# Gated Toeplitz convolution with a routed and shared expert feed-forward layer

A Trainium2 kernel in raw Bass, and a series of changes to it. Each change is traced through the code, then its result is given.

The kernel splits 16 batch items into four groups and walks numbered slots; `due` tells in which slot each engine does a step of a group. For each `s` from 0 to 31 the tensor engine runs one Toeplitz convolution unit of two heads into PSUM, the vector engine multiplies it into `terms`, and the Pool engine adds term rows for the later groups. `turn_r` sums and transposes `terms` through the two `tp` banks for the residual, then a second normalisation, router logits, a scatter to experts and the shared and routed feed-forward uses follow. For the gate and up products, tokens and weights are split into a rounded high half and a low half, and three matmuls replace one. Counting semaphores order the engines: each wait names the count that the increments of the work it needs add up to.

## The inputs

The reference program's inputs, by name, type and shape:

~~~text
x: float32 [16, 128, 256]
ctx_2048: float32 [16, 128, 256]
g_xattn: float32 [1]
g_ffn: float32 [1]
L0_xattn_ssm_kernel: float32 [16, 256]
L0_xattn_D: float32 [16]
L0_ffn_Wg: float32 [256, 8]
L0_ffn_W1: float32 [8, 256, 352]
L0_ffn_W3: float32 [8, 256, 352]
L0_ffn_W2: float32 [8, 352, 256]
L0_ffn_sw1: float32 [256, 352]
L0_ffn_sw3: float32 [256, 352]
L0_ffn_sw2: float32 [352, 256]
~~~

## The kernel

This version passes the check below. Parts that the changes do not touch are left out, as marked.

~~~python
from contextlib import ExitStack
import concourse.bass as bass
from concourse import mybir
F32 = mybir.dt.float32
F32R = mybir.dt.float32r
I32 = mybir.dt.int32
ALU = mybir.AluOpType
ACT = mybir.ActivationFunctionType
AX_X = mybir.AxisListType.X
P = 128
B, CH, L = 16, 128, 256
DH = 8
H = CH // DH
BLK = L // P
NG = 4
GB = B // NG
PL = BLK * GB
NPL = 36
KVH = NPL * PL
QPL = 12
CW = QPL * PL
E, HID, CAP = 8, 352, B * CH // 8
KPAD = L + P - 1
HC = (0, 128, HID - 128)
AGAIN = 2 * 128 - HC[2]
GUW, DW = 2 * 2 * HID, 3 * L
ROW = L + 2
HP = 3 * 128
SHW = 2 * 2 * HP
EPS = 1e-5
UNITS = H // 2
ROUNDED = (4, 5, 6, 7, 8, 10, 12, 14)
DOWN_SPLITS = [("shared", 4)] + [("expert", blk) for blk in ROUNDED if blk >= 8]
CONV = NG * UNITS
THREE_BANKS = 15
XRING, BRING = 4, 4
OUT_OF_RANGE = 4096.0
SPLIT_HIGH, SPLIT_SLOT = 9, 10
SETS = 5
SGS = 3
ROUTER_SLOT = 6
KVQ = 4 * KVH
KVRING = 5
REST_SLOT = 21
TERMS = 8
TURNS, TURNS_BEHIND = 22, 13
FULL_TERMS = 2
HEADS = 24
TROW = HEADS * 64
EXPERT_SPLIT_SLOT = CONV + 12
DOWN_SLOTS = {CONV + 5: 4, EXPERT_SPLIT_SLOT + 1: 8}
DOWN_LOW_SLOTS = {CONV + 5: 4, EXPERT_SPLIT_SLOT + 2: 8}
STEPS = {
    "ln1_stats": 1, "ln1_scale": 2, "ln1_apply": 2, "turn_q": 5,
    "turn_r0": 1, "turn_r1": 2, "residual0": 2, "residual1": 3, "ln2_stats": 3, "ln2_scale": 4, "ln2_apply": 5,
    "turn_xT": 6, "tokens_low": 7, "logits": 10, "exp": 10, "places": 12, "gate": 12, "scatter": 12,
}
FIRST_STEPS = {"ln2_stats": 3, "ln2_scale": 3, "ln2_apply": 4, "turn_xT": 7, "tokens_low": 7}
THIRD_STEPS = {"ln2_apply": 4, "turn_xT": 5, "tokens_low": 6, "logits": 8, "exp": 8, "places": 10, "gate": 10, "scatter": 10}
SECOND_STEPS = {"scatter": 13}
OWN_STEPS = (FIRST_STEPS, SECOND_STEPS, THIRD_STEPS)
LAST_STEPS = {
    "turn_r0": 1, "turn_r1": 1, "residual0": 2, "residual1": 2, "ln2_stats": 2, "ln2_scale": 2, "ln2_apply": 2,
    "turn_xT": 4, "tokens_low": 5, "logits": 7, "exp": 7, "gate": 8, "places": 9, "scatter": 9,
}
SCATTER_REST = {24: 0, CONV: 1}
POOL_SUMS = [("ln1", g) for g in range(1, NG)]
PREPARING = ("ln1_stats", "ln1_scale", "ln1_apply", "turn_q")
def due(step, s):
    if step in PREPARING:
        g, late = divmod(s - STEPS[step], UNITS)
        return g + 1 if late == 0 and 0 < g + 1 < NG else -1
    if s == CONV + LAST_STEPS[step]:
        return NG - 1
    for g, own in enumerate(OWN_STEPS):
        if s == UNITS * (g + 1) + own.get(step, STEPS[step]):
            return g
    return -1
def kv_due(s):
    g, i = divmod(s, UNITS)
    return (g + 1, i // 2) if i % 2 == 0 and g + 1 < NG else (-1, 0)
def unit(s):
    g, i = divmod(s, UNITS)
    return g, (i + 4 * (g % 2)) % UNITS
def z_place(s):
    return s % 3 if s < THREE_BANKS else (s - THREE_BANKS) % 2
def z_before(s):
    return max((k for k in range(s) if z_place(k) == z_place(s)), default=-1)
def quarter(g, i):
    return (i + 2 * (g % 2)) % 4
def first_head(g, u):
    return 2 * u + 8 * (g % 2)
def terms_of(g):
    return TERMS if g < FULL_TERMS else TERMS // 4 if g == NG - 1 else TERMS // 2
def shared_uses():
    first = {8 * g + 16 + i - 2 * (g == 2): ("gu", 2 * g + i, 2) for g in range(NG - 1) for i in range(2)}
    rest = []
    for g in range(2):
        m, n = 2 * g, 2 * g + 1
        rest += [("gu", m, 0), ("gu", m, 1), ("gu", n, 0), ("y", m, 0), ("gu", n, 1), ("y", n, 0)]
    rest[-3:] = [("gu", 3, 1), ("y", 2, 0)]
    rest += [("gu", 4, 0), ("y", 3, 0), ("gu", 6, 2), ("gu", 7, 2), ("gu", 4, 1), ("gu", 5, 0), ("gu", 5, 1), ("y", 4, 0),
             ("gu", 6, 0), ("gu", 6, 1), ("y", 5, 0), ("gu", 7, 0), ("gu", 7, 1), ("y", 6, 0), ("y", 7, 0)]
    at, s = {}, min(first)
    while rest or s <= max(first):
        if s in first:
            at[s] = first[s]
        elif s >= REST_SLOT:
            at[s] = rest.pop(0)
        s += 1
    return at
SHARED_AT = shared_uses()
SLOTS = max(SHARED_AT) + 1
XE_SLOT = SLOTS - 2
def expert_uses():
    uses = []
    for n in range(8, 16):
        uses += [("gu", n, 0), ("gu", n, 1)]
        if n > 8:
            uses += [("y", n - 1, 0)]
        uses += [("gu", n, 2)]
    return uses + [("y", 15, 0)]
FU = [SHARED_AT[s] for s in sorted(SHARED_AT)]
SHARED_USES = len(FU)
WIDE_USES = sum(s < CONV + 2 for s in SHARED_AT)
FU += expert_uses()
FU_AT = {use: n for n, use in enumerate(FU)}
GU_SEQ = [use for use in FU if use[0] == "gu"]
GU_NUM = {use: n for n, use in enumerate(GU_SEQ)}
SPLIT_SEQ = [use for use in GU_SEQ if use[1] in ROUNDED]
SPLIT_NUM = {use: n for n, use in enumerate(SPLIT_SEQ)}
def use_ahead(n):
    k = max((m for m in range(n) if FU[m][0] == "gu"), default=-1)
    return FU[k] if k >= 0 and FU[k] in SPLIT_NUM and all(FU[m][0] != "gu" for m in range(k + 1, n)) and n == k + 1 else None
def down_number(blk):
    return 0 if blk < 8 else DOWN_SPLITS.index(("expert", blk))
def gu_last(blk):
    return max(FU_AT[("gu", blk, c)] for c in range(3))
# ... lines 139 to 147 left out
TP = transposing_uses()
TP_AT = {use: n for n, use in enumerate(TP)}
BY_ACT = {"q": True, "xT": False, "xe": False, "r": False, "logits": False, "pos": False}
def build(nc, x, ctxt, kpad, skip_d, g_x, g_f, wg, w1, w3, w2, sw1, sw3, sw2, out):
    xd = nc.dram_tensor("xd_scratch", (E * CAP, ROW), F32, kind="Internal").ap()
    kskip = nc.dram_tensor("kskip_scratch", (H, KPAD), F32, kind="Internal").ap()
    out_rows = out.rearrange("b c l -> (b c) l")
    with ExitStack() as ctx:
        def sb(name, shape, dt=F32):
            return ctx.enter_context(nc.sbuf_tensor(name, shape, dt))
        def sem(name):
            return ctx.enter_context(nc.semaphore(name))
        x_sb = sb("x_sb", [P, B, L])
        with ExitStack() as convolving:
            ct = convolving.enter_context(nc.sbuf_tensor("ct", [P, 2, H * CW], F32))
            toep = convolving.enter_context(nc.sbuf_tensor("toep", [P, H, L], F32))
# ... lines 164 to 176 left out
        with ExitStack() as early:
            qr = early.enter_context(nc.sbuf_tensor("qr", [P, 2, H * QPL * PL], F32))
# ... lines 179 to 237 left out
        z = [ctx.enter_context(nc.psum_tensor(f"z{i}", [P, 2, 512], F32)) for i in range(2)]
        fbz = ctx.enter_context(nc.psum_tensor("fbz", [P, 2, 512], F32))
        fb = [fbz[:, i, :] for i in range(2)]
        z_banks = [*z, fbz]
        tp = [ctx.enter_context(nc.psum_tensor(f"tp{i}", [P, 512], F32)) for i in range(2)]
# ... lines 243 to 252 left out
        anti_turned = sem("anti_turned")
        diag_added = sem("diag_added")
        xn_dve = sem("xn_dve")
        small_in = sem("small_in")
        gates_in = sem("gates_in")
        gates_copied = sem("gates_copied")
        shared_gu_in = sem("shared_gu_in")
        shared_down_in = sem("shared_down_in")
        gu_in = [sem(f"gu_in{i}") for i in range(SETS)]
        down_in = [sem(f"down_in{i}") for i in range(SETS)]
        router_placed = sem("router_placed")
        lg_copied = sem("lg_copied")
        w_high = sem("w_high")
        w_low_dve = sem("w_low_dve")
        w_low_pool = sem("w_low_pool")
        xd_zeroed = sem("xd_zeroed")
        pool_consts = sem("pool_consts")
        dve_consts = sem("dve_consts")
        tanh_done = sem("tanh_done")
        skip_added = sem("skip_added")
        skip_stored = sem("skip_stored")
        kv_pool = sem("kv_pool")
        kv_dve = sem("kv_dve")
        kv_square = sem("kv_square")
        stats_done = sem("stats_done")
        rstd_done = sem("rstd_done")
        xn_done = sem("xn_done")
        xrow_done = sem("xrow_done")
        xrow_dve = sem("xrow_dve")
        q_done = sem("q_done")
        z_ready = sem("z_ready")
        prods = sem("prods")
        folded = sem("folded")
        expert_memory = sem("expert_memory")
        tp_ready = sem("tp_ready")
        tp_free_act = sem("tp_free_act")
        tp_free_dve = sem("tp_free_dve")
        f_ready = sem("f_ready")
        silu_done = sem("silu_done")
        x_high = sem("x_high")
        f_free = sem("f_free")
        hidden_high = sem("hidden_high")
        hidden_low = sem("hidden_low")
        down_high = sem("down_high")
        down_low = sem("down_low")
        shifted = sem("shifted")
# ... lines 299 to 310 left out
        stored = [sem(f"stored{i}") for i in range(2)]
        def view(t, off, dims, parts=P):
            a = t[:]
            row = a.ap[0][0]
            return bass.AP(a.tensor, a.offset + off, [[row, parts], *dims])
        def tp_wait(eng, n):
            if n >= 2:
                by_act = BY_ACT[TP[n - 2][0]]
                count = sum(BY_ACT[TP[k][0]] == by_act for k in range(n - 1))
                eng.wait_ge(tp_free_act if by_act else tp_free_dve, count)
# ... lines 321 to 329 left out
        def last_bank(t):
            return f_bank(len(FU) - 1 + t)[0]
        def plain(ap):
            return ap.bitcast(F32)
        def turned_high(eng, n):
            eng.wait_ge(x_high, sum(use[0] in ("xT", "xe") for use in TP[:n + 1]))
        def rows(blk, c):
            return HID - 256 if blk >= 8 and c == 2 else P
        def hidden(blk, c):
            return hL[:, blk % 4, :] if c == 2 else hT[:, blk % 2, c, :]
        def hidden_free(eng, blk, c):
            before = blk - (4 if c == 2 else 2)
            if before in ROUNDED:
                eng.wait_ge(hidden_low, SPLIT_NUM[("gu", before, c)] + 1)
            elif before >= 0:
                eng.wait_ge(f_ready, FU_AT[("y", before, 0)] + 1)
        def rounded_hidden(blk, c, low):
            return hid_tail[:, blk % 4, low, :] if c == 2 else hid_head[:, blk % 2, c, low, :]
        def rounded_down(blk, low, first=0, n=DW):
            return down_parts[:, down_number(blk) % 2, low, first:first + n]
        def raw_down(blk):
            return shared_down[:, :] if blk < 8 else down_set[(blk - 8) % SETS]
        def halves_ready(eng, blk):
            eng.wait_ge(hidden_low, 1 + max(SPLIT_NUM[("gu", blk, c)] for c in range(3)))
        norms = [("ln1", 0)]
        for s in range(SLOTS):
            norms += [(what, due(what + "_stats", s)) for what in ("ln1", "ln2") if due(what + "_stats", s) >= 0]
        NORM_AT = {what: n for n, what in enumerate(norms)}
        def norm_read(eng, n):
            what, g = norms[n]
            eng.wait_ge(xn_done if what == "ln1" else xrow_done, g + 1)
            if n == 0:
                eng.wait_ge(xn_dve, 1)
        def load_rows(sp, e):
            if e == 0:
                for i in range(2):
                    sp.wait_ge(scattered[i], 16 * B // 2)
            if e >= XRING:
                sp.wait_ge(tp_ready, TP_AT[("xe", e - XRING, 0)] + 1)
                sp.wait_ge(tok_done, e - XRING + 1)
                sp.wait_ge(f_free, FU_AT[("y", 8 + e - XRING, 0)] + 1)
            sp.dma_start(xe[:, e % XRING, :, :],
                         xd[e * CAP:(e + 1) * CAP, :].rearrange("(t p) n -> p t n", p=P)).then_inc(xe_in[e % XRING], 16)
        def kv_planes(g, i, o, a, dims_kv, dims_ct):
            return (view(kv, (4 * g + i) % KVRING * KVQ + o, [[KVH, 4], *dims_kv]),
                    view(ct, (g % 2) * H * CW + 4 * quarter(g, i) * CW + a, [[CW, 4], *dims_ct]))
        def kv_products(eng, g, i, first, done):
            n = 4 - first
            dst, left = kv_planes(g, i, 64 * first, 0, [[64, n], [1, 64]], [[0, n], [1, 64]])
            _, right = kv_planes(g, i, 0, PL * first, [], [[PL, n], [1, 64]])
            eng.tensor_tensor(dst, left, right, ALU.mult)
            dst, left = kv_planes(g, i, 256, 0, [[1, 32]], [[1, 32]])
            _, right = kv_planes(g, i, 0, 32, [], [[1, 32]])
            eng.tensor_tensor(dst, left, right, ALU.mult).then_inc(done, 1)
        def kv_place_free(eng, g, i):
            eng.wait_ge(ctx_in[g], 16)
            if 4 * g + i >= KVRING:
                eng.wait_ge(z_ready, 2 * (4 * g + i - KVRING) + 2)
# ... lines 388 to 391 left out
            def mul(row, col, zo, qo, td, zd, qd):
                return eng.tensor_tensor(view(terms, t0 + row * TROW + col, [[64, 2], *td]),
                                         view(src, zo, [[512, 2], *zd]),
                                         view(qr, q0 + qo, [[CW, 2], *qd]), ALU.mult)
# ... lines 396 to 403 left out
        def _(sp):
            def load_ctx(g):
                if g >= 2:
                    sp.wait_ge(kv_pool, 4 * (g - 2) + 3)
                    sp.wait_ge(kv_square, 4 * (g - 2) + 3)
                    if g == 2:
                        sp.wait_ge(kv_dve, 1)
                sp.dma_start(ct[:, g % 2, :], ctxt[g]).then_inc(ctx_in[g], 16)
            def load_x(g):
                if g == 0:
                    for i, done in ((0, x_half), (2, x_in[0])):
                        sp.dma_start(x_sb[:, i:i + 2, :], x[i:i + 2].rearrange("b c l -> c b l")).then_inc(done, 16)
                    return
                sp.dma_start(x_sb[:, GB * g:GB * (g + 1), :],
                             x[GB * g:GB * (g + 1)].rearrange("b c l -> c b l")).then_inc(x_in[g], 16)
            def load_toeplitz(k):
                h, n = (4 * k, 4) if k else (2, 2)
                src = bass.AP(kskip.tensor, kskip.offset + h * KPAD, [[1, P], [KPAD, n], [1, L]])
                sp.dma_start(toep[:, h:h + n, :], src).then_inc(toep_in[k], 16)
            def load_gu(dst, a1, a3, done):
                for m, a in ((0, a1), (1, a3)):
                    sp.dma_start(dst[:, m * 2 * HID:(m + 1) * 2 * HID].rearrange("p (k n) -> p k n", k=2),
                                 a.rearrange("(k p) n -> p k n", p=P)).then_inc(done, 16)
            def load_shared_gu():
                raw = shared_gu[:, :].rearrange("p (m k n) -> p m k n", m=2, k=2)
                for m, a in ((0, sw1), (1, sw3)):
                    w = a.rearrange("(k p) n -> p k n", p=P)
                    sp.dma_start(raw[:, m, :, 0:2 * P], w[:, :, 0:2 * P]).then_inc(shared_gu_in, 16)
                    sp.dma_start(raw[:, m, :, 2 * P + AGAIN:HP], w[:, :, 2 * P:HID]).then_inc(shared_gu_in, 16)
            def load_tail(dst, a2, done, first):
                sp.dma_start(dst[:, 0:2 * L].rearrange("p (k n) -> p k n", k=2),
                             a2[0:256, :].rearrange("(k p) n -> p k n", p=P)).then_inc(done, 16)
                sp.dma_start(dst[first:first + HID - 256, 2 * L:3 * L], a2[256:HID, :]).then_inc(done, 16)
            def load_expert(e):
                if e == 0:
                    sp.wait_ge(tp_ready, TP_AT[("r", NG - 1, 1)] + 1)
                if e >= SETS:
                    sp.wait_ge(w_low_dve, e - SETS + 2)
                    sp.wait_ge(f_ready, FU_AT[("y", 8 + e - SETS, 0)] + 1)
                load_gu(gu_set[e % SETS], w1[e], w3[e], gu_in[e % SETS])
                load_tail(down_set[e % SETS], w2[e], down_in[e % SETS], 0)
# ... lines 445 to 468 left out
            for n in range(8):
                if n == 2:
                    for e in range(SETS):
                        load_expert(e)
                sp.wait_ge(f_free, FU_AT[("y", n, 0)] + 1)
                sp.dma_start(out[2 * n:2 * n + 2].rearrange("b c l -> c b l"),
                             x_sb[:, 2 * n:2 * n + 2, :]).then_inc(base_stored, 16)
# ... lines 476 to 485 left out
        def _(pool):
            linked = [0]
            def chain(ins):
                linked[0] += 1
                ins.then_inc(plink, 1)
                pool.wait_ge(plink, linked[0])
            def scale_and_bias(n):
# ... lines 493 to 513 left out
            pool.affine_select(out=tri[:, :], in_=ones[:, :], compare_op=ALU.is_ge, fill=0.0, base=-1,
                               pattern=[[1, P]], channel_multiplier=-1).then_inc(pool_consts, 1)
            pool.iota(ebase[:, :, :], pattern=[[0, GB], [CAP, E]], base=0, channel_multiplier=0,
                      allow_small_or_imprecise_dtypes=True).then_inc(pool_consts, 1)
            pool.iota(prio[:, :, :], pattern=[[0, GB], [-1, E]], base=E, channel_multiplier=0,
                      allow_small_or_imprecise_dtypes=True).then_inc(pool_consts, 1)
            scale_and_bias(1)
            def fold(s):
                g, u = unit(s)
                pool.wait_ge(prods, s + 1)
                low, high = (view(terms, first_head(g, u) * 64 + i * 4 * TROW, [[TROW, 4], [1, 128]])
                             for i in range(2))
                ins = pool.tensor_tensor(low, low, high, ALU.add)
                if g == NG - 1:
                    chain(ins)
                    low, high = (view(terms, first_head(g, u) * 64 + i * 2 * TROW, [[TROW, 2], [1, 128]])
                                 for i in range(2))
                    ins = pool.tensor_tensor(low, low, high, ALU.add)
                ins.then_inc(folded, 1)
            def scatter(g, parts):
                for b in parts:
                    n = GB * g + b
                    pool.indirect_dma_start(
                        out=xd, out_offset=bass.IndirectOffsetOnAxis(ap=dest[:, n:n + 1], axis=0),
                        in_=xrow[:, g % 2, b, :], in_offset=None, bounds_check=E * CAP - 1,
                        oob_is_err=False).then_inc(scattered[g % 2], 16)
            def split_up():
                pool.wait_ge(w_high, 1)
                up = slice(2 * HP, 4 * HP)
                pool.tensor_tensor(wl_gu[0][:, up], shared_gu[:, up], plain(wh_gu[0][:, up]),
                                   ALU.subtract).then_inc(w_low_pool, 1)
            for s in range(SLOTS):
                g, i = kv_due(s)
                if g >= 0:
                    kv_place_free(pool, g, i)
                    kv_products(pool, g, i, 1, kv_pool)
                if 1 <= s <= CONV and unit(s - 1)[0] >= FULL_TERMS:
                    fold(s - 1)
                for what in ("ln1", "ln2"):
                    if due(what + "_scale", s) >= 0 and (what, due(what + "_scale", s)) != ("ln1", 1):
                        scale_and_bias(NORM_AT[(what, due(what + "_scale", s))])
                if s == SLOTS - 1:
                    pool.wait_ge(z_ready, CONV)
                    pool.memset(bg[:, :, :, :], 0.0).then_inc(pool_consts, 1)
                g = due("scatter", s)
                if s in SCATTER_REST:
                    scatter(SCATTER_REST[s], range(2, GB))
                if g >= 0:
                    if g == 0:
# ... lines 563 to 573 left out
            def gather(e):
# ... lines 575 to 578 left out
                if e >= BRING:
                    pool.wait_ge(f_free, FU_AT[("y", 8 + e - BRING, 0)] + 1)
                for t in range(2):
                    pool.indirect_dma_start(
# ... lines 583 to 586 left out
            for e in range(E):
                if e + 1 < E:
                    gather(e + 1)
                for t in range(2):
                    pool.wait_ge(f_free, FU_AT[("y", 8 + e, 0)] + 1 + (t if e == E - 1 else 0))
                    pool.indirect_dma_start(
                        out=out_rows, out_offset=bass.IndirectOffsetOnAxis(ap=tok[:, e, t:t + 1], axis=0),
# ... lines 594 to 596 left out
        def _(act):
            def normalise(n, dst, free):
                what, g = norms[n]
                act.wait_ge(rstd_done, n + 1)
                free()
                for b in range(2 if n in (0, len(norms) - 1) else GB):
                    last = act.activation(dst(b), x_sb[:, GB * g + b, :], ACT.Identity,
                                          bias=nbias[:, b:b + 1], scale=rstd[:, b:b + 1])
                last.then_inc(xn_done if what == "ln1" else xrow_done, 1)
            def norm1(g):
                def free():
                    if g >= 1:
                        act.wait_ge(tp_ready, TP_AT[("q", g - 1, 1)] + 1)
                normalise(NORM_AT[("ln1", g)], lambda b: xn[:, b, :], free)
            def norm2(g):
                def free():
                    if g == 1:
                        act.wait_ge(xd_zeroed, 16 * 4)
                    if g >= 2:
                        act.wait_ge(scattered[g % 2], 16 * GB)
                normalise(NORM_AT[("ln2", g)], lambda b: xrow[:, g % 2, b, 0:L], free)
            def squares(g, i):
                kv_place_free(act, g, i)
                dst, src = kv_planes(g, i, 0, 0, [[1, 64]], [[1, 64]])
                act.activation(dst, src, ACT.Square).then_inc(kv_square, 1)
            def q_copy(g):
                o = (g % 2) * H * QPL * PL
                if g >= 2:
                    act.wait_ge(prods, UNITS * (g - 1))
                for k in range(BLK):
                    n = TP_AT[("q", g, k)]
# ... lines 628 to 632 left out
                act.activation(view(qr, o + DH * PL, [[QPL * PL, H], [1, 4 * PL]]),
                               view(qr, o, [[QPL * PL, H], [1, 4 * PL]]), ACT.Copy).then_inc(q_done, 1)
            def xT_high(g):
                if g >= 2:
                    act.wait_ge(f_ready, gu_last(2 * (g - 2) + 1) + 1)
                for k in range(2):
                    n = TP_AT[("xT", g, k)]
                    act.wait_ge(tp_ready, n + 1)
                    act.activation(xTh[:, g % 2, k, :], tp[n % 2][:, :], ACT.Copy).then_inc(x_high, 1)
            def exponentials(g):
                act.wait_ge(shifted, g + 1)
                if g >= 1:
                    act.wait_ge(gate_done, g)
                act.activation(ex[:, :, :], sh[:, :, :], ACT.Exp).then_inc(exp_done, 1)
            def silu(n):
                kind, blk, c = FU[n]
                if kind != "gu":
                    return
                k = GU_NUM[FU[n]]
                act.wait_ge(f_ready, n + 1)
                if k >= SGS:
                    act.wait_ge(f_free, FU_AT[GU_SEQ[k - SGS]] + 1)
                bank, _ = f_bank(n)
                if blk < 8 and c == 2:
                    if blk >= 2:
                        act.wait_ge(tp_ready, TP_AT[("logits", blk // 2 - 1, 0)] + 1)
                    act.activation(lgT[:, blk % 2 * 256:(blk % 2 + 1) * 256], bank[0:E, 0:256],
                                   ACT.Copy).then_inc(lg_copied, 1)
                n = rows(blk, c)
                act.activation(sg[0:n, k % SGS, :], bank[0:n, 0:256], ACT.Silu).then_inc(silu_done, 1)
            def hidden_to_high(n):
                use = use_ahead(n)
                if use is None:
                    return
                _, blk, c = use
                act.wait_ge(f_free, FU_AT[use] + 1)
                act.wait_ge(z_ready, CONV)
                before = blk - (4 if c == 2 else 2)
                if before in ROUNDED:
                    act.wait_ge(f_ready, FU_AT[("y", before, 0)] + 1)
                k = rows(blk, c)
                act.activation(rounded_hidden(blk, c, 0)[0:k], hidden(blk, c)[0:k], ACT.Copy).then_inc(hidden_high, 1)
            def down_to_high(blk):
                w = down_number(blk)
                act.wait_ge(z_ready, CONV)
                if blk < 8:
                    act.wait_ge(shared_down_in, 32)
                else:
                    act.wait_ge(down_in[(blk - 8) % SETS], 32 * ((blk - 8) // SETS + 1))
                if w >= 2:
                    last = 7 if w == 2 else DOWN_SPLITS[w - 2][1]
                    act.wait_ge(f_ready, FU_AT[("y", last, 0)] + 1)
                act.activation(rounded_down(blk, 0), raw_down(blk), ACT.Copy).then_inc(down_high, 1)
            def xe_high(e):
                n = TP_AT[("xe", e, 0)]
                act.wait_ge(tp_ready, n + 1)
                act.wait_ge(f_ready, gu_last((5, 7)[e] if e < 2 else 8 + e - 2) + 1)
                act.activation(xTh[:, e % 2, :, 0:CAP], tp[n % 2][:, :].rearrange("p (k n) -> p k n", k=2),
                               ACT.Copy).then_inc(x_high, 1)
            def weights_high(w):
# ... lines 693 to 699 left out
                if e == 0:
                    act.wait_ge(prods, CONV)
                else:
                    act.wait_ge(f_ready, gu_last(8 + e - 2) + 1)
                act.activation(wh_gu[w % 2][:, 0:GUW], gu_set[e % SETS], ACT.Copy).then_inc(w_high, 1)
            act.dma_start(kp[:, :], kpad).then_inc(skip_in, 16)
# ... lines 706 to 762 left out
        def _(dve):
            linked = [0]
            def chain(ins):
                linked[0] += 1
                ins.then_inc(link, 1)
                dve.wait_ge(link, linked[0])
            def norm_stats(n, first=0):
                what, g = norms[n]
                if n >= 1:
# ... lines 772 to 779 left out
                if norms[n] in POOL_SUMS:
                    ins.then_inc(stats_done, 1)
                    return
                chain(ins)
                dve.tensor_scalar(veps[:, :], mv[:, :, 1], EPS, None, ALU.add)
                dve.tensor_scalar(mneg[:, :], mv[:, :, 0], -1.0, None, ALU.mult).then_inc(stats_done, 1)
            def last_norm():
                g = NG - 1
                dve.wait_ge(rstd_done, len(norms))
                dve.wait_ge(scattered[g % 2], 16 * GB)
                for b in range(2, GB):
                    ins = dve.tensor_scalar(xrow[:, g % 2, b, 0:L], x_sb[:, GB * g + b, :], rstd[:, b:b + 1],
                                            nbias[:, b:b + 1], ALU.mult, ALU.add)
                ins.then_inc(xrow_dve, 1)
            def products(s):
                g, i = divmod(s, UNITS)
                dve.wait_ge(z_ready, s + 1)
                dve.wait_ge(q_done, g + 1)
                before = g - 2 if i < 4 else g - 1
                if before >= 0 and i % 4 == 0:
                    dve.wait_ge(tp_ready, TP_AT[("r", before, 1)] + 1)
                multiply(dve, s, z_banks[z_place(s)]).then_inc(prods, 1)
            def first_residual(g, k):
                n = TP_AT[("r", g, k)]
# ... lines 804 to 807 left out
                ins = dve.scalar_tensor_tensor(out=xb, in0=tp[n % 2][:, :], scalar=tg[:, 0:1], in1=xb,
                                               op0=ALU.mult, op1=ALU.add)
                ins.then_inc(tp_free_dve, 1)
                dve.wait_ge(tp_free_dve, sum(not BY_ACT[k[0]] for k in TP[:n + 1]))
            def bcast(t):
                return view(t, 0, [[1, GB], [0, E]])
# ... lines 814 to 860 left out
            def feed_forward(n):
# ... lines 862 to 875 left out
                else:
# ... lines 877 to 881 left out
                    for t in range(2):
# ... lines 883 to 889 left out
                        if last or t == 1:
                            ins.then_inc(f_free, 1)
            def hidden_to_low(n):
                use = use_ahead(n)
# ... lines 894 to 901 left out
            def down_to_low(blk):
                dve.wait_ge(down_high, down_number(blk) + 1)
                dve.tensor_tensor(rounded_down(blk, 1), raw_down(blk), plain(rounded_down(blk, 0)),
                                  ALU.subtract).then_inc(down_low, 1)
            def turned_low(g, k):
                n = TP_AT[("xT", g, k)]
                turned_high(dve, n)
                dve.tensor_tensor(xTl[:, g % 2, k, :], tp[n % 2][:, :], plain(xTh[:, g % 2, k, :]),
                                  ALU.subtract).then_inc(tp_free_dve, 1)
            def expert_tokens_low(e):
                n = TP_AT[("xe", e, 0)]
                turned_high(dve, n)
                dve.tensor_tensor(xTl[:, e % 2, :, 0:CAP], tp[n % 2][:, :].rearrange("p (k n) -> p k n", k=2),
                                  plain(xTh[:, e % 2, :, 0:CAP]), ALU.subtract).then_inc(tp_free_dve, 1)
            def weights_low(w):
                dve.wait_ge(w_high, w + 1)
                raw, cols = (shared_gu, slice(0, 2 * HP)) if w == 0 else (gu_set[(w - 1) % SETS], slice(0, GUW))
                dve.tensor_tensor(wl_gu[w % 2][:, cols], raw[:, cols], plain(wh_gu[w % 2][:, cols]),
                                  ALU.subtract).then_inc(w_low_dve, 1)
            def tokens_of_slots(e):
                dve.wait_ge(xe_in[e % XRING], 16 * (e // XRING + 1))
                v = xe[:, e % XRING, :, L + 1]
                chain(dve.tensor_scalar(tv[:, :], v, 0.0, OUT_OF_RANGE, ALU.is_equal, ALU.mult))
                ins = dve.scalar_tensor_tensor(out=tok[:, e, :], in0=tv[:, :], scalar=-1.0, in1=v,
                                               op0=ALU.add, op1=ALU.add)
                ins.then_inc(tok_done, 1)
                dve.wait_ge(tok_done, e + 1)
            dve.memset(mhalf[:, :], -0.5).then_inc(dve_consts, 1)
# ... lines 930 to 935 left out
            dve.wait_ge(skip_in, 32)
            dve.tensor_tensor(kp[:, P - 1:P], kp[:, P - 1:P], dcol[:, :], ALU.add).then_inc(skip_added, 1)
            dve.wait_ge(pool_consts, 1)
            dve.tensor_scalar(d_of[:, :], ident[0:H, 0:2], dcol[:, 0:1], None, ALU.mult).then_inc(d_chosen, 1)
            norm_stats(0)
            dve.wait_ge(rstd_done, 1)
            for b in range(2, GB):
                ins = dve.tensor_scalar(xn[:, b, :], x_sb[:, b, :], rstd[:, b:b + 1], nbias[:, b:b + 1], ALU.mult, ALU.add)
            ins.then_inc(xn_dve, 1)
            dve.wait_ge(ctx_first, 16)
            kv_products(dve, 0, 0, 0, kv_dve)
# ... lines 947 to 949 left out
            for h in range(2):
                dve.scalar_tensor_tensor(out=toep[:, h, 0:P], in0=fb[0][:, 0:P], scalar=d_bc[:, h:h + 1],
                                         in1=toep[:, h, 0:P], op0=ALU.mult, op1=ALU.add).then_inc(diag_added, 1)
            for s in range(SLOTS):
                for k in range(2):
# ... lines 955 to 1010 left out
        def _(pe):
            def convolve(s):
                g, u = unit(s)
                i = s % UNITS // 2
                if g == 0 and i == 0:
                    pe.wait_ge(kv_dve, 1)
                else:
                    pe.wait_ge(kv_pool, 4 * g + i)
                    pe.wait_ge(kv_square, 4 * g + i)
                if s == 0:
                    pe.wait_ge(diag_added, 2)
                elif g == 0 and (s == 1 or u % 2 == 0):
                    pe.wait_ge(toep_in[u // 2], 16)
                if z_before(s) >= 0:
                    pe.wait_ge(prods, z_before(s) + 1)
                elif z_place(s) == 2:
                    pe.wait_ge(gates_copied, 1)
                zs = z_banks[z_place(s)]
                for k in range(2):
                    h = 2 * u + k
                    o = (4 * g + i) % KVRING * KVQ + h % 4 * KVH
                    pe.matmul(view(zs, k * 512 + GB, [[PL, NPL], [1, GB]]), toep[:, h, P:2 * P],
                              view(kv, o, [[PL, NPL], [1, GB]]), start=True, stop=False,
                              skip_group_check=True)
                    mm = pe.matmul(zs[:, k, 0:KVH], toep[:, h, 0:P], view(kv, o, [[1, KVH]]),
                                   start=False, stop=True, skip_group_check=True)
                mm.then_inc(z_ready, 1)
            def turn_q(g):
                pe.wait_ge(xn_done, g + 1)
                if g == 0:
                    pe.wait_ge(xn_dve, 1)
                for k in range(BLK):
                    n = TP_AT[("q", g, k)]
                    tp_wait(pe, n)
                    for b in range(GB):
                        mm = pe.transpose(tp[n % 2][:, b * P:(b + 1) * P], xn[:, b, k * P:(k + 1) * P], ident[:, :])
                    mm.then_inc(tp_ready, 1)
            def turn_r(g, k):
                pe.wait_ge(prods, UNITS * (g + 1))
                if g >= FULL_TERMS:
                    pe.wait_ge(folded, UNITS * (g + 1 - FULL_TERMS))
                n = TP_AT[("r", g, k)]
                tp_wait(pe, n)
                for j in range(2 * BLK):
                    b, blk = 2 * k + j // BLK, j % BLK
                    for t in range(terms_of(g)):
                        src = view(terms, t * TROW + first_head(g, 0) * 64 + blk * GB + b, [[PL, CH]])
                        mm = pe.matmul(tp[n % 2][:, j * P:(j + 1) * P], src, ident[:, :], is_transpose=True,
                                       start=(t == 0), stop=(t == terms_of(g) - 1))
                mm.then_inc(tp_ready, 1)
            def turn_xT(g):
                pe.wait_ge(xrow_done, g + 1)
                if g == NG - 1:
                    pe.wait_ge(xrow_dve, 1)
                for k in range(2):
                    n = TP_AT[("xT", g, k)]
                    tp_wait(pe, n)
                    for b in range(GB):
                        mm = pe.transpose(tp[n % 2][:, b * P:(b + 1) * P],
                                          xrow[:, g % 2, b, k * P:(k + 1) * P], ident[:, :])
                    mm.then_inc(tp_ready, 1)
            def wait_xT(g):
                pe.wait_ge(tp_free_dve, sum(not BY_ACT[k[0]] for k in TP[:TP_AT[("xT", g, 1)] + 1]))
            def logits(g):
                n = TP_AT[("logits", g, 0)]
                tp_wait(pe, n)
                pe.wait_ge(lg_copied, 2 * (g + 1))
                for b in range(GB):
                    mm = pe.transpose(tp[n % 2][:, b * E:(b + 1) * E], lgT[:, b * P:(b + 1) * P], ident[0:E, 0:E])
                mm.then_inc(tp_ready, 1)
            def places(g):
                n = TP_AT[("pos", g, 0)]
                tp_wait(pe, n)
# ... lines 1084 to 1091 left out
            def feed_forward(n):
                kind, blk, c = FU[n]
                bank, before = f_bank(n)
                if before is None:
                    pe.wait_ge(prods, CONV)
                elif before >= 0:
                    pe.wait_ge(f_free, before + 1)
                else:
                    pe.wait_ge(prods, THREE_BANKS)
                e = blk - 8
                if kind == "gu":
# ... lines 1103 to 1108 left out
                            pe.wait_ge(tp_free_dve, sum(not BY_ACT[k[0]] for k in TP[:TP_AT[("xe", e, 0)] + 1]))
                        pe.wait_ge(w_low_dve, w + 1)
                    place = blk // 2 % 2 if e < 0 else e % 2
                    first = (blk % 2) * 256 if e < 0 else 0
                    for m in range(2):
                        for k in range(2):
                            col = (m * 2 + k) * (HP if e < 0 else HID) + c * P
                            for j, (wt, xt) in enumerate(((wh_gu, xTh), (wl_gu, xTh), (wh_gu, xTl))):
                                mm = pe.matmul(bank[0:rows(blk, c), m * 256:(m + 1) * 256],
                                               wt[w % 2][:, col:col + rows(blk, c)],
                                               xt[:, place, k, first:first + 256],
                                               start=(k == 0 and j == 0), stop=(k == 1 and j == 2))
                    mm.then_inc(f_ready, 1)
                elif n == len(FU) - 1:
                    pe.wait_ge(down_in[e % SETS], 32 * (e // SETS + 1))
                    pe.wait_ge(f_free, f_bank(n + 1)[1] + 1)
                    for t, c in ((0, 0), (0, 1), (1, 0), (0, 2), (1, 1), (1, 2)):
                        pe.wait_ge(f_free, FU_AT[("gu", blk, c)] + 1)
                        mm = pe.matmul(last_bank(t)[:, 0:L], hidden(blk, c)[0:rows(blk, c), t * P:(t + 1) * P],
                                       down_set[e % SETS][0:rows(blk, c), c * L:(c + 1) * L],
                                       start=(c == 0), stop=(c == 2))
                        if c == 2:
                            mm.then_inc(f_ready, 1)
                elif blk in ROUNDED:
                    halves_ready(pe, blk)
                    pe.wait_ge(down_low, down_number(blk) + 1)
                    for t in range(2):
                        for c in range(3):
                            for j, (h_low, d_low) in enumerate(((0, 0), (0, 1), (1, 0))):
                                mm = pe.matmul(bank[:, t * L:(t + 1) * L],
                                               rounded_hidden(blk, c, h_low)[0:rows(blk, c), t * P:(t + 1) * P],
                                               rounded_down(blk, d_low, c * L, L)[0:rows(blk, c), :],
                                               start=(c == 0 and j == 0), stop=(c == 2 and j == 2))
                    mm.then_inc(f_ready, 1)
                else:
                    pe.wait_ge(f_free, gu_last(blk) + 1)
                    if e < 0:
                        pe.wait_ge(shared_down_in, 32)
# ... lines 1147 to 1149 left out
                    for t in range(2):
                        for c in range(3):
                            mm = pe.matmul(bank[:, t * L:(t + 1) * L],
                                           hidden(blk, c)[0:rows(blk, c), t * P:(t + 1) * P],
                                           down[0:rows(blk, c), c * L:(c + 1) * L], start=(c == 0), stop=(c == 2))
                    mm.then_inc(f_ready, 1)
            def turn_xe(e):
                n = TP_AT[("xe", e, 0)]
                tp_wait(pe, n)
                pe.wait_ge(xe_in[e % XRING], 16 * (e // XRING + 1))
                for k in range(2):
                    for t in range(2):
                        mm = pe.transpose(tp[n % 2][:, k * CAP + t * P:k * CAP + (t + 1) * P],
                                          xe[:, e % XRING, t, k * P:(k + 1) * P], ident[:, :])
                mm.then_inc(tp_ready, 1)
            pe.wait_ge(pool_consts, 2)
            pe.transpose(fb[0][:, 0:P], anti[:, :], ident[:, :]).then_inc(anti_turned, 1)
            def turns(n):
                for _ in range(n):
                    pe.transpose(tp[1][:, 0:P], ident[:, :], ident[:, :])
            turns(TURNS)
            pe.wait_ge(dve_consts, 2)
            pe.wait_ge(d_chosen, 1)
            pe.matmul(fb[1][:, 0:2], ones[0:H, :], d_of[:, :], start=True, stop=True).then_inc(spread, 1)
            turns(TURNS_BEHIND)
            turn_q(0)
            convolve(0)
            pe.wait_ge(d_in, 1)
            pe.wait_ge(gates_in, 32)
            pe.matmul(fb[1][:, 2:4], ones[0:1, :], gates[:, :], start=True, stop=True).then_inc(spread, 1)
            for s in range(SLOTS):
                if 1 <= s < CONV:
                    convolve(s)
                if s in SHARED_AT:
                    feed_forward(FU_AT[SHARED_AT[s]])
                if due("logits", s) >= 0:
                    logits(due("logits", s))
# ... lines 1187 to 1213 left out
def kernel(**inputs):
# ... lines 1215 to 1218 left out
    args = [nc.dram_tensor(name, v.shape, F32, kind="ExternalInput").ap() for name, v in arrays.items()]
    out = nc.dram_tensor("out", (B, CH, L), F32, kind="ExternalOutput").ap()
# ... lines 1221 to 1224 left out
~~~

## The check

Each version is built for the chip and then run in the instruction-level simulator with its race detector on. The run must end, and the outputs must be finite and agree with the reference within bounds. A version can fail by a data race (a PSUM bank conflict among them), a semaphore race, a deadlock, NaN or inf, wrong values, a read of memory that it has not written, or a refusal by the build. The simulator fills memory that was never written with NaN and refuses most reads of bytes that still belong to an earlier tile.

## Change 1, to the kernel above

This one passes the check and is taken as given; some later changes start from it.

~~~diff
--- before.py
+++ after.py
@@ -43,7 +43,7 @@
 KVRING = 5
 REST_SLOT = 21
 TERMS = 8
-TURNS, TURNS_BEHIND = 22, 13
+TURNS = 22
 FULL_TERMS = 2
 HEADS = 24
 TROW = HEADS * 64
@@ -55,10 +55,9 @@
     "turn_r0": 1, "turn_r1": 2, "residual0": 2, "residual1": 3, "ln2_stats": 3, "ln2_scale": 4, "ln2_apply": 5,
     "turn_xT": 6, "tokens_low": 7, "logits": 10, "exp": 10, "places": 12, "gate": 12, "scatter": 12,
 }
-FIRST_STEPS = {"ln2_stats": 3, "ln2_scale": 3, "ln2_apply": 4, "turn_xT": 7, "tokens_low": 7}
-THIRD_STEPS = {"ln2_apply": 4, "turn_xT": 5, "tokens_low": 6, "logits": 8, "exp": 8, "places": 10, "gate": 10, "scatter": 10}
-SECOND_STEPS = {"scatter": 13}
-OWN_STEPS = (FIRST_STEPS, SECOND_STEPS, THIRD_STEPS)
+FIRST_STEPS = {"ln2_stats": 3, "ln2_scale": 3, "ln2_apply": 4, "turn_xT": 7, "tokens_low": 8}
+THIRD_STEPS = {"ln2_apply": 4, "logits": 9, "exp": 9, "places": 10, "gate": 10, "scatter": 10}
+OWN_STEPS = (FIRST_STEPS, {}, THIRD_STEPS)
 LAST_STEPS = {
     "turn_r0": 1, "turn_r1": 1, "residual0": 2, "residual1": 2, "ln2_stats": 2, "ln2_scale": 2, "ln2_apply": 2,
     "turn_xT": 4, "tokens_low": 5, "logits": 7, "exp": 7, "gate": 8, "places": 9, "scatter": 9,
@@ -91,9 +90,9 @@
 def first_head(g, u):
     return 2 * u + 8 * (g % 2)
 def terms_of(g):
-    return TERMS if g < FULL_TERMS else TERMS // 4 if g == NG - 1 else TERMS // 2
+    return TERMS if g < FULL_TERMS else TERMS // 2
 def shared_uses():
-    first = {8 * g + 16 + i - 2 * (g == 2): ("gu", 2 * g + i, 2) for g in range(NG - 1) for i in range(2)}
+    first = {8 * g + 16 + i - (g == 2): ("gu", 2 * g + i, 2) for g in range(NG - 1) for i in range(2)}
     rest = []
     for g in range(2):
         m, n = 2 * g, 2 * g + 1
@@ -523,13 +522,7 @@
                 pool.wait_ge(prods, s + 1)
                 low, high = (view(terms, first_head(g, u) * 64 + i * 4 * TROW, [[TROW, 4], [1, 128]])
                              for i in range(2))
-                ins = pool.tensor_tensor(low, low, high, ALU.add)
-                if g == NG - 1:
-                    chain(ins)
-                    low, high = (view(terms, first_head(g, u) * 64 + i * 2 * TROW, [[TROW, 2], [1, 128]])
-                                 for i in range(2))
-                    ins = pool.tensor_tensor(low, low, high, ALU.add)
-                ins.then_inc(folded, 1)
+                pool.tensor_tensor(low, low, high, ALU.add).then_inc(folded, 1)
             def scatter(g, parts):
                 for b in parts:
                     n = GB * g + b
@@ -1171,7 +1164,7 @@
             pe.wait_ge(dve_consts, 2)
             pe.wait_ge(d_chosen, 1)
             pe.matmul(fb[1][:, 0:2], ones[0:H, :], d_of[:, :], start=True, stop=True).then_inc(spread, 1)
-            turns(TURNS_BEHIND)
+            turns(TURNS)
             turn_q(0)
             convolve(0)
             pe.wait_ge(d_in, 1)
~~~

## Change 2, on top of change 1

~~~diff
--- before.py
+++ after.py
@@ -43,8 +43,10 @@
 KVRING = 5
 REST_SLOT = 21
 TERMS = 8
-TURNS = 22
-FULL_TERMS = 2
+TURNS, TURNS_BEHIND = 22, 13
+FULL_TERMS = 1
+SUMS = {4: (0, 4), 7: (4, 3)}
+SUMMED = 7
 HEADS = 24
 TROW = HEADS * 64
 EXPERT_SPLIT_SLOT = CONV + 12
@@ -55,7 +57,7 @@
     "turn_r0": 1, "turn_r1": 2, "residual0": 2, "residual1": 3, "ln2_stats": 3, "ln2_scale": 4, "ln2_apply": 5,
     "turn_xT": 6, "tokens_low": 7, "logits": 10, "exp": 10, "places": 12, "gate": 12, "scatter": 12,
 }
-FIRST_STEPS = {"ln2_stats": 3, "ln2_scale": 3, "ln2_apply": 4, "turn_xT": 7, "tokens_low": 8}
+FIRST_STEPS = {"ln2_stats": 3, "ln2_scale": 3, "ln2_apply": 4, "turn_xT": 7, "tokens_low": 7}
 THIRD_STEPS = {"ln2_apply": 4, "logits": 9, "exp": 9, "places": 10, "gate": 10, "scatter": 10}
 OWN_STEPS = (FIRST_STEPS, {}, THIRD_STEPS)
 LAST_STEPS = {
@@ -261,6 +263,7 @@
         down_in = [sem(f"down_in{i}") for i in range(SETS)]
         router_placed = sem("router_placed")
         lg_copied = sem("lg_copied")
+        router_ready = sem("router_ready")
         w_high = sem("w_high")
         w_low_dve = sem("w_low_dve")
         w_low_pool = sem("w_low_pool")
@@ -282,6 +285,7 @@
         z_ready = sem("z_ready")
         prods = sem("prods")
         folded = sem("folded")
+        summed = sem("summed")
         expert_memory = sem("expert_memory")
         tp_ready = sem("tp_ready")
         tp_free_act = sem("tp_free_act")
@@ -523,6 +527,11 @@
                 low, high = (view(terms, first_head(g, u) * 64 + i * 4 * TROW, [[TROW, 4], [1, 128]])
                              for i in range(2))
                 pool.tensor_tensor(low, low, high, ALU.add).then_inc(folded, 1)
+            def sum_rows(g, first, n):
+                pool.wait_ge(prods, UNITS * g + first + n)
+                low, high = (view(terms, first_head(g, unit(UNITS * g + first)[1]) * 64 + i * 4 * TROW,
+                                  [[TROW, 4], [1, 128 * n]]) for i in range(2))
+                pool.dma_start(low, high, accum_op=ALU.add).then_inc(summed, 16)
             def scatter(g, parts):
                 for b in parts:
                     n = GB * g + b
@@ -536,11 +545,15 @@
                 pool.tensor_tensor(wl_gu[0][:, up], shared_gu[:, up], plain(wh_gu[0][:, up]),
                                    ALU.subtract).then_inc(w_low_pool, 1)
             for s in range(SLOTS):
+                if s - UNITS in SUMS:
+                    sum_rows(1, *SUMS[s - UNITS])
+                if s == UNITS + SUMMED + 1:
+                    fold(s - 1)
                 g, i = kv_due(s)
                 if g >= 0:
                     kv_place_free(pool, g, i)
                     kv_products(pool, g, i, 1, kv_pool)
-                if 1 <= s <= CONV and unit(s - 1)[0] >= FULL_TERMS:
+                if UNITS + SUMMED + 1 < s <= CONV:
                     fold(s - 1)
                 for what in ("ln1", "ln2"):
                     if due(what + "_scale", s) >= 0 and (what, due(what + "_scale", s)) != ("ln1", 1):
@@ -651,6 +664,9 @@
                         act.wait_ge(tp_ready, TP_AT[("logits", blk // 2 - 1, 0)] + 1)
                     act.activation(lgT[:, blk % 2 * 256:(blk % 2 + 1) * 256], bank[0:E, 0:256],
                                    ACT.Copy).then_inc(lg_copied, 1)
+                act.wait_ge(f_ready, n + 1)
+                if k >= SGS:
+                    act.wait_ge(f_free, FU_AT[GU_SEQ[k - SGS]] + 1)
                 n = rows(blk, c)
                 act.activation(sg[0:n, k % SGS, :], bank[0:n, 0:256], ACT.Silu).then_inc(silu_done, 1)
             def hidden_to_high(n):
@@ -1041,7 +1057,8 @@
             def turn_r(g, k):
                 pe.wait_ge(prods, UNITS * (g + 1))
                 if g >= FULL_TERMS:
-                    pe.wait_ge(folded, UNITS * (g + 1 - FULL_TERMS))
+                    pe.wait_ge(summed, 16 * len(SUMS))
+                    pe.wait_ge(folded, UNITS * g - SUMMED)
                 n = TP_AT[("r", g, k)]
                 tp_wait(pe, n)
                 for j in range(2 * BLK):
@@ -1111,6 +1128,8 @@
                                                wt[w % 2][:, col:col + rows(blk, c)],
                                                xt[:, place, k, first:first + 256],
                                                start=(k == 0 and j == 0), stop=(k == 1 and j == 2))
+                        if m == 0 and e < 0 and c == 2:
+                            mm.then_inc(router_ready, 1)
                     mm.then_inc(f_ready, 1)
                 elif n == len(FU) - 1:
                     pe.wait_ge(down_in[e % SETS], 32 * (e // SETS + 1))
@@ -1164,7 +1183,7 @@
             pe.wait_ge(dve_consts, 2)
             pe.wait_ge(d_chosen, 1)
             pe.matmul(fb[1][:, 0:2], ones[0:H, :], d_of[:, :], start=True, stop=True).then_inc(spread, 1)
-            turns(TURNS)
+            turns(TURNS_BEHIND)
             turn_q(0)
             convolve(0)
             pe.wait_ge(d_in, 1)
~~~

This change sums group 1's first seven units of `terms` by accumulating DMAs, folds the eighth, adds `router_ready`, repeats two waits in `silu`, and retimes `tokens_low` and `turns`. Two things are to be checked: whether `sum_rows` and `fold` together add each unit's rows exactly once, after its products, and whether the counts of `summed` and `folded` awaited in `turn_r` cover every addition it reads.

`sum_rows` waits for `prods` at 12 in slot 12 and at 15 in slot 15, so units 8 to 11 and then 12 to 14 have their products. Unit 8 maps to head 16, and `128 * n` with `n` at 4 covers columns 1024 to 1535. Unit 12 maps to head 8 and covers 512 to 895. `s == UNITS + SUMMED + 1` calls `fold(15)` in slot 16, once `prods` is 16, for head 14, columns 896 to 1023. The three ranges are disjoint and fill the group's 1024 columns, and each adds rows 4 to 7 into rows 0 to 3 once.

Each transfer adds 16 to `summed`, and `turn_r` awaits `16 * len(SUMS)`, which is 32, the whole total. The Trainium skill's page "DMA: Bandwidth & Descriptors" says that only the full count means all data landed. `UNITS * g - SUMMED` is 1, 9 and 17; `fold` runs in slot 16, then in 17 to 24 and 25 to 32, giving 1, 9 and 17. Every addition that `turn_r` reads is counted.

Verdict: it passes the check.

Result: the version passed the check.

## Change 3, on top of change 2

~~~diff
--- before.py
+++ after.py
@@ -57,7 +57,7 @@
     "turn_r0": 1, "turn_r1": 2, "residual0": 2, "residual1": 3, "ln2_stats": 3, "ln2_scale": 4, "ln2_apply": 5,
     "turn_xT": 6, "tokens_low": 7, "logits": 10, "exp": 10, "places": 12, "gate": 12, "scatter": 12,
 }
-FIRST_STEPS = {"ln2_stats": 3, "ln2_scale": 3, "ln2_apply": 4, "turn_xT": 7, "tokens_low": 7}
+FIRST_STEPS = {"ln2_stats": 3, "ln2_scale": 3, "ln2_apply": 4, "turn_xT": 7, "tokens_low": 8}
 THIRD_STEPS = {"ln2_apply": 4, "logits": 9, "exp": 9, "places": 10, "gate": 10, "scatter": 10}
 OWN_STEPS = (FIRST_STEPS, {}, THIRD_STEPS)
 LAST_STEPS = {
@@ -263,7 +263,6 @@
         down_in = [sem(f"down_in{i}") for i in range(SETS)]
         router_placed = sem("router_placed")
         lg_copied = sem("lg_copied")
-        router_ready = sem("router_ready")
         w_high = sem("w_high")
         w_low_dve = sem("w_low_dve")
         w_low_pool = sem("w_low_pool")
@@ -664,9 +663,6 @@
                         act.wait_ge(tp_ready, TP_AT[("logits", blk // 2 - 1, 0)] + 1)
                     act.activation(lgT[:, blk % 2 * 256:(blk % 2 + 1) * 256], bank[0:E, 0:256],
                                    ACT.Copy).then_inc(lg_copied, 1)
-                act.wait_ge(f_ready, n + 1)
-                if k >= SGS:
-                    act.wait_ge(f_free, FU_AT[GU_SEQ[k - SGS]] + 1)
                 n = rows(blk, c)
                 act.activation(sg[0:n, k % SGS, :], bank[0:n, 0:256], ACT.Silu).then_inc(silu_done, 1)
             def hidden_to_high(n):
@@ -1128,8 +1124,6 @@
                                                wt[w % 2][:, col:col + rows(blk, c)],
                                                xt[:, place, k, first:first + 256],
                                                start=(k == 0 and j == 0), stop=(k == 1 and j == 2))
-                        if m == 0 and e < 0 and c == 2:
-                            mm.then_inc(router_ready, 1)
                     mm.then_inc(f_ready, 1)
                 elif n == len(FU) - 1:
                     pe.wait_ge(down_in[e % SETS], 32 * (e // SETS + 1))
~~~

This change removes `router_ready` and the second pair of waits in `silu`, and moves the first group's `tokens_low` from step 7 to step 8. Two things are to be checked: whether `turned_low` in its new slot completes `xTl` before `feed_forward` reads it, with no cyclic wait, and whether the waits left in `silu` order its reads of `bank` and its write of `sg`.

`turn_xT` of group 0 stays in slot 8 + 7 = 15, and `turned_low` is now due in slot 16, where `SHARED_AT` holds `("gu", 0, 2)`. `xT_high` awaits `tp_ready` from slot 15 and, with `g` below 2, no earlier use of `xTh`; its copies raise `x_high` to 1 and 2, the counts that `turned_high` awaits. The subtractions into `xTl` raise `tp_free_dve`, which `wait_xT` counts through `("xT", 0, 1)`. `convolve(16)` precedes `feed_forward` in the tensor engine's loop, so `products(16)` also gets its `z_ready`. The next turn, `turn_r(1, 0)`, is due in slot 17. The handoff runs one way.

In `silu` the waits on `f_ready` at `n + 1` and on `f_free` for `GU_SEQ[k - SGS]` remain ahead of `bank, _ = f_bank(n)`. Both reads of `bank`, the `lgT` copy and the `ACT.Silu`, come after them in the same stream, and the removed pair awaited identical counts. `f_ready` comes from the use's final matmul, and `f_free` from the use three earlier in the `sg` ring. The reads and the write stay ordered.

Verdict: it passes the check.

Result: the version passed the check.

## Change 4, on top of change 1

~~~diff
--- before.py
+++ after.py
@@ -43,7 +43,7 @@
 KVRING = 5
 REST_SLOT = 21
 TERMS = 8
-TURNS = 22
+TURNS, TURNS_BEHIND = 22, 13
 FULL_TERMS = 2
 HEADS = 24
 TROW = HEADS * 64
@@ -55,7 +55,7 @@
     "turn_r0": 1, "turn_r1": 2, "residual0": 2, "residual1": 3, "ln2_stats": 3, "ln2_scale": 4, "ln2_apply": 5,
     "turn_xT": 6, "tokens_low": 7, "logits": 10, "exp": 10, "places": 12, "gate": 12, "scatter": 12,
 }
-FIRST_STEPS = {"ln2_stats": 3, "ln2_scale": 3, "ln2_apply": 4, "turn_xT": 7, "tokens_low": 8}
+FIRST_STEPS = {"ln2_stats": 3, "ln2_scale": 3, "ln2_apply": 4, "turn_xT": 7, "tokens_low": 7}
 THIRD_STEPS = {"ln2_apply": 4, "logits": 9, "exp": 9, "places": 10, "gate": 10, "scatter": 10}
 OWN_STEPS = (FIRST_STEPS, {}, THIRD_STEPS)
 LAST_STEPS = {
~~~

This change moves the first group's `tokens_low` from step 8 to step 7, the step of its `turn_xT`, and defines `TURNS_BEHIND` beside `TURNS`. Two things are to be checked: whether `turned_low` can wait for `x_high` in the slot of `turn_xT` without a cycle among the engines, and whether the increments of `tp_free_dve` still come in the order that `TP` assumes.

`turn_xT` of group 0 and `turned_low` both fall in slot 15 now. In that slot the tensor engine runs `convolve(15)`, which awaits `prods` at 13 because `z_before(15)` is 12. Slot 15 is not in `SHARED_AT`, whose first slot is 16, and `logits` begins in 18. `turn_xT` awaits `xrow_done`, whose `ln2_apply` is due in slot 12, and `tp` banks last held by `turn_q` of slot 13, which the scalar engine frees. `xT_high` then awaits `tp_ready` alone, since `g` is below 2, and `turned_low` awaits `x_high` at 1 and 2. Nothing on this path waits for `turned_low`, so no cycle forms.

The vector engine frees the two `r` turns of group 0 in slots 10 and 11, by `residual0` and `residual1`. `turned_low` follows in slot 15 with the third and fourth increments of `tp_free_dve`. The tensor engine's next turn is `turn_r(1, 0)` in slot 17, and its `residual0` comes in slot 18. The increments thus keep the order of the turns, `r`, `r`, `xT`, `xT`, `r`, and the counts that `tp_wait` and `wait_xT` await still name the right bank.

Verdict: it passes the check.

Result: the version passed the check.
